# Start-up loads of the LSTM residual kernel: which engine issues the bias DMAs, and where in its stream

A Trainium2 kernel in raw Bass, reviewed for correctness before it was run.

## The reference

~~~python
import numpy as np
import jax
import jax.numpy as jnp
def _softmax(x, axis=-1):
    return jax.nn.softmax(x, axis=axis)
def _gelu(x):
    return jax.nn.gelu(x, approximate=True)
def _silu(x):
    return jax.nn.silu(x)
def _sigmoid(x):
    return jax.nn.sigmoid(x)
def _layernorm(x, axis=-1, eps=1e-05):
    m = jnp.mean(x, axis=axis, keepdims=True)
    v = jnp.var(x, axis=axis, keepdims=True)
    return (x - m) / jnp.sqrt(v + eps)
def _scatter_add(tgt, idx, src, axis=0):
    return tgt.at[idx].add(src)
def _segment_sum(src, seg, n):
    return jax.ops.segment_sum(src, seg, n)
kernel_name = 'mk_cond_resid_d1_seqx_r2_45fdf4'
def setup_inputs(seed: int=0):
    np.random.seed(seed)
    _w = jnp.asarray
    def _rec_inputs():
        import jax
        import jax.numpy as jnp
        _rk = jax.random.key(seed)
        x = -0.000125 + 0.9999 * jax.random.normal(jax.random.fold_in(_rk, 1), (32, 512, 512), jnp.float32)
        _lenS = 512 - jax.random.randint(jax.random.fold_in(_rk, 7), (32,), 0, max(1, 512 // 4) + 1, jnp.int32)
        _lenS2 = 512 - jax.random.randint(jax.random.fold_in(_rk, 8), (32,), 0, max(1, 512 // 4) + 1, jnp.int32)
        cond_1024 = -0.00493535 + 1.00056 * jax.random.normal(jax.random.fold_in(_rk, 11), (32, 512), jnp.float32)
        return (x, cond_1024)
    x, cond_1024 = _rec_inputs()
    def _L0_cond_setup():
        import jax, jax.numpy as jnp
        import numpy as np
        import math
        N, T, D, H = (64, 256, 512, 512)
        key = jax.random.key(seed)
        k1, k2, k3, k4 = jax.random.split(key, 4)
        x = jax.random.normal(k1, (N, T, D), dtype=jnp.float32)
        h0 = jax.random.normal(k2, (N, H), dtype=jnp.float32)
        Wx = jax.random.normal(k3, (D, 4 * H), dtype=jnp.float32) / math.sqrt(D)
        Wh = jax.random.normal(k4, (H, 4 * H), dtype=jnp.float32) / math.sqrt(H)
        b = jnp.zeros((4 * H,), dtype=jnp.float32)
        return {'x': x, 'h0': h0, 'Wx': Wx, 'Wh': Wh, 'b': b}
    _L0_cond_all = _L0_cond_setup()
    _L0_cond_in = {k: v for k, v in _L0_cond_all.items() if k in ('Wx', 'Wh', 'b')}
    del _L0_cond_all
    return {'x': x, 'cond_1024': cond_1024, 'L0_cond_Wx': _L0_cond_in['Wx'], 'L0_cond_Wh': _L0_cond_in['Wh'], 'L0_cond_b': _L0_cond_in['b']}
def reference(x, cond_1024, L0_cond_Wx, L0_cond_Wh, L0_cond_b):
    import jax
    import jax.numpy as jnp
    def _L0_cond_ref(x, h0, Wx, Wh, b):
        import jax, jax.numpy as jnp
        import numpy as np
        import math
        N, T, D, H = (64, 256, 512, 512)
        Hdim = h0.shape[1]
        c0 = jnp.zeros_like(h0)
        xW = jnp.einsum('ntd,dk->tnk', x, Wx) + b
        def step(carry, xw_t):
            prev_h, prev_c = carry
            a = xw_t + prev_h @ Wh
            i = jax.nn.sigmoid(a[:, :Hdim])
            f = jax.nn.sigmoid(a[:, Hdim:2 * Hdim])
            o = jax.nn.sigmoid(a[:, 2 * Hdim:3 * Hdim])
            g = jnp.tanh(a[:, 3 * Hdim:])
            next_c = f * prev_c + i * g
            next_h = o * jnp.tanh(next_c)
            return ((next_h, next_c), next_h)
        _, hs = jax.lax.scan(step, (h0, c0), xW)
        return jnp.transpose(hs, (1, 0, 2))
    x = x + _L0_cond_ref(x, cond_1024, L0_cond_Wx, L0_cond_Wh, L0_cond_b)
    return x
_drawn_inputs = setup_inputs
def setup_inputs(seed=0):
    import zlib
    import numpy as np
    out = dict(_drawn_inputs(seed))
    spreads = {'L0_cond_b': (0.0, 0.1)}
    factors = {}
    for name, (base, spread) in spreads.items():
        noise = np.random.default_rng([zlib.crc32(name.encode()), seed]).standard_normal(out[name].shape)
        drawn = base * np.exp(spread * noise) if base else spread * noise
        out[name] = jnp.asarray(drawn.astype(out[name].dtype))
    for name, factor in factors.items():
        out[name] = (out[name] * factor).astype(out[name].dtype)
    return out
~~~

## The kernel before

This version passed the check below.

~~~python
from contextlib import ExitStack
import concourse.bass as bass
from concourse import mybir
ALU = mybir.AluOpType
ACT = mybir.ActivationFunctionType
F32 = mybir.dt.float32
F16 = mybir.dt.float16
P = 128
GATES = 4
WSCALE = 64.0
BODY = 8
SLOTS = 4
ITEM_AHEAD = 6
XT_AHEAD = 10
def lstm_residual(nc, x, h0, w_x, w_h, bias, out):
    N, T, D = x.shape
    H = h0.shape[1]
    J = D // P
    assert D == H and J * N == P and w_x.shape[1] == GATES * H
    G = GATES * P
    GROUP = P // N
    assert GROUP == J and BODY == 2 * GROUP
    RING = BODY * SLOTS
    CHUNKS = T // BODY
    TAIL = 2 * BODY
    assert T % BODY == 0 and T >= 2 * RING and XT_AHEAD < TAIL
    X_DMA = 16 * J
    MOVE_DMA = 16
    UNSCALE = 1.0 / WSCALE
    x_v = [x[:, :, j * P:(j + 1) * P] for j in range(J)]
    out_v = [out[:, :, j * P:(j + 1) * P] for j in range(J)]
    w_v = [w.rearrange("(j k e) g -> k j e g", j=J, k=J)[k] for w in (w_x, w_h) for k in range(J)]
    with ExitStack() as ctx:
        def sb(name, shape, dt):
            return ctx.enter_context(nc.sbuf_tensor(name, shape, dt))
        def psum(name, shape, dt):
            return ctx.enter_context(nc.psum_tensor(name, shape, dt))
        def sem(name):
            return ctx.enter_context(nc.semaphore(name))
        w_hi = sb("w_hi", [P, 2, J, J, G], F16)
        w_lo = sb("w_lo", [P, 2, J, J, G], F16)
        w_raw = sb("w_raw", [P, 2 * J, GATES * H], F32)
        bias_raw = sb("bias_raw", [P, J, G], F32)
        bias_sc = sb("bias_sc", [P, J, G], F32)
        x_ring = sb("x_ring", [P, RING * P], F32)
        h0_raw = sb("h0_raw", [P, P], F32)
        x_parts = sb("x_parts", [P, 2, P], F16)
        xT = sb("xT", [P, 2, 2, J, N, GROUP], F16)
        xw_stage = sb("xw_stage", [P, 2, G], F32)
        xw = sb("xw", [P, 2, GROUP, G], F32)
        h_hi = sb("h_hi", [P, P], F16)
        h_lo = sb("h_lo", [P, P], F16)
        h_full = sb("h_full", [P, P], F32)
        hT_hi = sb("hT_hi", [P, P], F16)
        hT_lo = sb("hT_lo", [P, P], F16)
        i_f = sb("i_f", [P, 2 * P], F32)
        g_gate = sb("g_gate", [P, P], F32)
        o_gate = sb("o_gate", [P, P], F32)
        c_state = sb("c_state", [P, P], F32)
        i_g = sb("i_g", [P, P], F32)
        f_c = sb("f_c", [P, P], F32)
        tanh_c = sb("tanh_c", [P, P], F32)
        gates = [psum(f"gates{p}", [P, G], F32) for p in range(2)]
        xw_ps = [psum(f"xw_ps{p}", [P, G], F32) for p in range(2)]
        w_loaded = [sem(f"w_loaded{n}") for n in range(2 * J)]
        bias_loaded = sem("bias_loaded")
        h0_loaded = sem("h0_loaded")
        w_hi_ready = sem("w_hi_ready")
        w_lo_ready = sem("w_lo_ready")
        bias_ready = sem("bias_ready")
        banks_open = sem("banks_open")
        c_zeroed = sem("c_zeroed")
        x_loaded = sem("x_loaded")
        out_stored = sem("out_stored")
        x_hi_ready = sem("x_hi_ready")
        x_lo_ready = sem("x_lo_ready")
        xT_ready = sem("xT_ready")
        xw_in_psum = sem("xw_in_psum")
        xw_staged = sem("xw_staged")
        xw_moved = [sem(f"xw_moved{p}") for p in range(2)]
        seeded = sem("seeded")
        gates_ready = sem("gates_ready")
        if_ready = sem("if_ready")
        g_ready = sem("g_ready")
        o_ready = sem("o_ready")
        i_g_ready = sem("i_g_ready")
        c_ready = sem("c_ready")
        tanh_c_ready = sem("tanh_c_ready")
        h_hi_ready = sem("h_hi_ready")
        h_full_ready = sem("h_full_ready")
        h_lo_ready = sem("h_lo_ready")
        hT_hi_ready = sem("hT_hi_ready")
        hT_lo_ready = sem("hT_lo_ready")
        out_ready = sem("out_ready")
        block = ctx.enter_context(nc.Block())
        def steps(engine, step):
            with nc.Fori(0, T - TAIL, BODY, engines=(engine,), hint_back_edge=True) as t0:
                for s in range(BODY):
                    step(t0 + s, s, TAIL)
            for t in range(T - TAIL, T):
                step(t, t % BODY, T - 1 - t)
        @block.sync
        def _(sp):
            def in_ring(j, slot):
                rows = x_ring[j * N:(j + 1) * N, bass.ds(slot * (BODY * P), BODY * P)]
                return rows.rearrange("n (t f) -> n t f", f=P)
            def load(slot, t0):
                for j in range(J):
                    sp.dma_start(in_ring(j, slot), x_v[j][:, bass.ds(t0, BODY), :]).then_inc(x_loaded, 16)
            def store(slot, t0):
                for j in range(J):
                    sp.dma_start(out_v[j][:, bass.ds(t0, BODY), :], in_ring(j, slot)).then_inc(out_stored, 16)
            def move(m, m8):
                j, group = m8 % GROUP, m8 // GROUP
                sp.wait_ge(xw_staged, m + 1)
                sp.dma_start(xw[j * N:(j + 1) * N, group, :, :], xw_stage[:, m8 % 2, :]
                             ).then_inc(xw_moved[m8 % 2], MOVE_DMA)
            def chunk(c, first=False, moves=BODY, loads=True):
                slot = (c + (SLOTS - 1)) % SLOTS
                t_in, t_out = (c + (SLOTS - 1)) * BODY, (c - 1) * BODY
                if not isinstance(c, int):
                    slot, t_in, t_out = sp.snap(slot), sp.snap(t_in), sp.snap(t_out)
                for s in range(BODY):
                    if s < moves:
                        move(c * BODY + s + ITEM_AHEAD, (s + ITEM_AHEAD) % BODY)
                    if s == 3 and not first:
                        sp.wait_ge(out_ready, c * BODY)
                        store(slot, t_out)
                    if s == BODY - 1 and loads:
                        if not first:
                            sp.wait_ge(out_stored, c * X_DMA)
                        load(slot, t_in)
            load(0, 0)
            for n in range(J):
                sp.dma_start(w_raw[:, n, :], w_v[n]).then_inc(w_loaded[n], 16)
            for n in range(J, 2 * J):
                sp.dma_start(w_raw[:, n, :], w_v[n]).then_inc(w_loaded[n], 16)
            sp.wait_ge(x_loaded, X_DMA)
            load(1, BODY)
            sp.wait_ge(x_loaded, 2 * X_DMA)
            load(2, 2 * BODY)
            for m in range(ITEM_AHEAD):
                move(m, m)
            chunk(0, first=True)
            with sp.Fori(1, CHUNKS - (SLOTS - 1)) as c:
                chunk(c)
            for c in range(CHUNKS - (SLOTS - 1), CHUNKS - 1):
                chunk(c, loads=False)
            chunk(CHUNKS - 1, moves=BODY - ITEM_AHEAD, loads=False)
            sp.wait_ge(out_ready, T)
            store((CHUNKS - 1) % SLOTS, T - BODY)
            sp.wait_ge(out_stored, CHUNKS * X_DMA)
        @block.tensor
        def _(pe):
            def recur(parity, k, stationary, w, last=False):
                for j in range(J):
                    mm = nc.tensor.matmul(gates[parity][j * N:(j + 1) * N, :], stationary[:, k * N:(k + 1) * N],
                                          w[:, 1, k, j, :], start=False, stop=last, skip_group_check=True)
                return mm
            def project(m8):
                j, group = m8 % GROUP, m8 // GROUP
                products = [(k, 0, w_hi) for k in range(J)] + [(k, 0, w_lo) for k in range(J)] \
                    + [(k, 1, w_hi) for k in range(J)]
                for n, (k, part, w) in enumerate(products):
                    mm = nc.tensor.matmul(xw_ps[m8 % 2][:, :],
                                          xT[:, group, part, k, :, :].rearrange("f n r -> f (n r)"),
                                          w[:, 0, k, j, :], start=(n == 0), stop=(n == len(products) - 1))
                return mm
            def step(t, s, left):
                now = t + 1 if isinstance(t, int) else pe.snap(t + 1)
                pe.wait_ge(seeded, now)
                pe.wait_ge(hT_hi_ready, now)
                for k in range(J):
                    recur(s % 2, k, hT_hi, w_hi)
                for k in range(J):
                    recur(s % 2, k, hT_hi, w_lo)
                pe.wait_ge(hT_lo_ready, now)
                for k in range(J):
                    mm = recur(s % 2, k, hT_lo, w_hi, last=(k == J - 1))
                mm.then_inc(gates_ready, 1)
                if left >= ITEM_AHEAD:
                    m8 = (s + ITEM_AHEAD) % BODY
                    if m8 % GROUP == 0:
                        pe.wait_ge(xT_ready, t + (ITEM_AHEAD + GROUP))
                    project(m8).then_inc(xw_in_psum, 1)
            pe.wait_ge(w_hi_ready, 1)
            for p in range(2):
                mm = nc.tensor.matmul(gates[p][:, :], w_hi[:, 0, 0, 0, 0:P], w_hi[:, 0, 0, 0, :],
                                      start=True, stop=True)
            mm.then_inc(banks_open, 1)
            pe.wait_ge(w_lo_ready, J)
            for m in range(ITEM_AHEAD):
                if m % GROUP == 0:
                    pe.wait_ge(xT_ready, m + GROUP)
                if m >= 2:
                    pe.wait_ge(xw_staged, m - 1)
                project(m).then_inc(xw_in_psum, 1)
            pe.wait_ge(w_lo_ready, 2 * J)
            pe.wait_ge(xw_staged, ITEM_AHEAD)
            steps(mybir.EngineType.PE, step)
        @block.scalar
        def _(act):
            def seed(t, s):
                if s % GROUP == 0:
                    for p in range(2):
                        act.wait_ge(xw_moved[p], (t + GROUP) * (MOVE_DMA // 2))
                nc.scalar.activation(gates[s % 2][:, :], xw[:, s // GROUP, s % GROUP, :],
                                     ACT.Copy).then_inc(seeded, 1)
            def step(t, s, left):
                act.wait_ge(gates_ready, t + 1)
                bank = gates[s % 2]
                nc.scalar.activation(i_f[:, :], bank[:, 0:2 * P], ACT.Sigmoid,
                                     scale=UNSCALE).then_inc(if_ready, 1)
                nc.scalar.activation(g_gate[:, :], bank[:, 3 * P:4 * P], ACT.Tanh,
                                     scale=UNSCALE).then_inc(g_ready, 1)
                nc.scalar.activation(o_gate[:, :], bank[:, 2 * P:3 * P], ACT.Sigmoid,
                                     scale=UNSCALE).then_inc(o_ready, 1)
                act.wait_ge(c_ready, t + 1)
                nc.scalar.activation(tanh_c[:, :], c_state[:, :], ACT.Tanh).then_inc(tanh_c_ready, 1)
                if left >= 2:
                    act.wait_ge(o_ready, t + 1)
                    seed(t + 2, (s + 2) % BODY)
            def load_bias():
                for j in range(J):
                    src = bias.rearrange("(o g f) -> o g f", o=1, g=GATES)[:, :, j * P:(j + 1) * P]
                    act.dma_start(bias_raw[:, j, :].rearrange("p (g f) -> p g f", g=GATES),
                                  src.broadcast_to([P, GATES, P])).then_inc(bias_loaded, 16)
            def split_hi(n):
                act.wait_ge(w_loaded[n], 16)
                src = w_raw[:, n, :].rearrange("p (g j f) -> p j g f", g=GATES, j=J)
                dst = w_hi[:, n // J, n % J, :, :].rearrange("p j (g f) -> p j g f", g=GATES)
                for j in range(J):
                    a = nc.scalar.activation(dst[:, j, :, :], src[:, j, :, :], ACT.Copy, scale=WSCALE)
                a.then_inc(w_hi_ready, 1)
            act.dma_start(h0_raw[:, :], h0.rearrange("n (j f) -> j n f", j=J)).then_inc(h0_loaded, 16)
            act.preload_act_table_set("sigmoid_and_others")
            for n in range(J):
                split_hi(n)
                if n == 0:
                    load_bias()
            act.wait_ge(bias_loaded, 16 * J)
            nc.scalar.activation(bias_sc[:, :, :], bias_raw[:, :, :], ACT.Copy, scale=WSCALE).then_inc(bias_ready, 1)
            for n in range(J, 2 * J):
                split_hi(n)
            act.wait_ge(banks_open, 1)
            seed(0, 0)
            seed(1, 1)
            steps(mybir.EngineType.Activation, step)
        @block.vector
        def _(dve):
            def in_ring(t):
                return x_ring[:, bass.ds((t % RING) * P, P)]
            def prepare_x(t, s):
                count = t + 1 if isinstance(t, int) else dve.snap(t + 1)
                nc.vector.tensor_copy(x_parts[:, 0, :], in_ring(t)).then_inc(x_hi_ready, 1)
                dve.wait_ge(x_hi_ready, count)
                nc.vector.tensor_tensor(x_parts[:, 1, :], in_ring(t), x_parts[:, 0, :],
                                        ALU.subtract).then_inc(x_lo_ready, 1)
                dve.wait_ge(x_lo_ready, count)
                nc.vector.transpose(xT[:, s // GROUP, :, :, :, s % GROUP],
                                    x_parts[:, :, :].rearrange("p a (k n) -> p a k n", k=J)).then_inc(xT_ready, 1)
            def stage(m, m8):
                dve.wait_ge(xw_in_psum, m + 1)
                if not isinstance(m, int) or m >= 2:
                    dve.wait_ge(xw_moved[m8 % 2], (m - m8 % 2) * (MOVE_DMA // 2))
                nc.vector.tensor_tensor(xw_stage[:, m8 % 2, :], xw_ps[m8 % 2][:, :], bias_sc[:, m8 % GROUP, :],
                                        ALU.add).then_inc(xw_staged, 1)
            def transpose_h(ready, part, to, done, count):
                dve.wait_ge(ready, count)
                nc.vector.transpose(to[:, :], part[:, :]).then_inc(done, 1)
            def step(t, s, left):
                now = t + 1 if isinstance(t, int) else dve.snap(t + 1)
                dve.wait_ge(if_ready, now)
                nc.vector.tensor_tensor(f_c[:, :], i_f[:, P:2 * P], c_state[:, :], ALU.mult)
                dve.wait_ge(g_ready, now)
                nc.vector.tensor_tensor(i_g[:, :], i_f[:, 0:P], g_gate[:, :], ALU.mult).then_inc(i_g_ready, 1)
                dve.wait_ge(i_g_ready, now)
                nc.vector.tensor_tensor(c_state[:, :], i_g[:, :], f_c[:, :], ALU.add).then_inc(c_ready, 1)
                dve.wait_ge(tanh_c_ready, now)
                if left:
                    nc.vector.tensor_tensor(h_hi[:, :], o_gate[:, :], tanh_c[:, :],
                                            ALU.mult).then_inc(h_hi_ready, 1)
                    transpose_h(h_hi_ready, h_hi, hT_hi, hT_hi_ready, t + 2)
                nc.vector.tensor_tensor(h_full[:, :], o_gate[:, :], tanh_c[:, :],
                                        ALU.mult).then_inc(h_full_ready, 1)
                dve.wait_ge(h_full_ready, now)
                if left:
                    nc.vector.tensor_tensor(h_lo[:, :], h_full[:, :], h_hi[:, :],
                                            ALU.subtract).then_inc(h_lo_ready, 1)
                    transpose_h(h_lo_ready, h_lo, hT_lo, hT_lo_ready, t + 2)
                if left >= ITEM_AHEAD:
                    stage(t + ITEM_AHEAD, (s + ITEM_AHEAD) % BODY)
                if left >= XT_AHEAD:
                    if (s + XT_AHEAD) % BODY == 0:
                        dve.wait_ge(x_loaded, (t + (XT_AHEAD + BODY)) * (X_DMA // BODY))
                    prepare_x(t + XT_AHEAD, (s + XT_AHEAD) % BODY)
                nc.vector.tensor_tensor(in_ring(t), in_ring(t), h_full[:, :], ALU.add).then_inc(out_ready, 1)
            def split_lo(n):
                dve.wait_ge(w_hi_ready, n + 1)
                src = w_raw[:, n, :].rearrange("p (g j f) -> p j g f", g=GATES, j=J)
                hi = w_hi[:, n // J, n % J, :, :].rearrange("p j (g f) -> p j g f", g=GATES)
                lo = w_lo[:, n // J, n % J, :, :].rearrange("p j (g f) -> p j g f", g=GATES)
                for j in range(J):
                    v = nc.vector.scalar_tensor_tensor(out=lo[:, j, :, :], in0=src[:, j, :, :], scalar=WSCALE,
                                                       in1=hi[:, j, :, :], op0=ALU.mult, op1=ALU.subtract)
                v.then_inc(w_lo_ready, 1)
            nc.vector.memset(c_state[:, :], 0.0).then_inc(c_zeroed, 1)
            dve.wait_ge(h0_loaded, 16)
            nc.vector.tensor_copy(h_hi[:, :], h0_raw[:, :]).then_inc(h_hi_ready, 1)
            transpose_h(h_hi_ready, h_hi, hT_hi, hT_hi_ready, 1)
            nc.vector.tensor_tensor(h_lo[:, :], h0_raw[:, :], h_hi[:, :], ALU.subtract).then_inc(h_lo_ready, 1)
            transpose_h(h_lo_ready, h_lo, hT_lo, hT_lo_ready, 1)
            dve.wait_ge(x_loaded, X_DMA)
            for t in range(2 * GROUP):
                if t:
                    dve.wait_ge(xT_ready, t)
                prepare_x(t, t)
                if t >= GROUP:
                    split_lo(t - GROUP)
            dve.wait_ge(bias_ready, 1)
            for m in range(GROUP):
                stage(m, m)
                split_lo(J + m)
            dve.wait_ge(x_loaded, 2 * X_DMA)
            for t in range(BODY, XT_AHEAD):
                dve.wait_ge(xT_ready, t)
                prepare_x(t, t % BODY)
            for m in range(GROUP, ITEM_AHEAD):
                stage(m, m)
            dve.wait_ge(c_zeroed, 1)
            steps(mybir.EngineType.DVE, step)
_INS = ['x', 'cond_1024', 'L0_cond_Wx', 'L0_cond_Wh', 'L0_cond_b']
def kernel(**inputs):
    import numpy as _np
    import concourse.bacc as _bacc
    from concourse import mybir as _mybir
    from concourse.bass_utils import run_bass_kernel_spmd as _run
    nc = _bacc.Bacc("TRN2", target_bir_lowering=False, num_devices=1)
    arrays, args = {}, []
    for name in _INS:
        a = _np.ascontiguousarray(inputs[name])
        arrays[f"in_{name}_dram"] = a
        args.append(nc.dram_tensor(f"in_{name}_dram", a.shape, _mybir.dt.from_np(a.dtype), kind="ExternalInput").ap())
    o = nc.dram_tensor("out_0_dram", inputs['x'].shape, _mybir.dt.float32, kind="ExternalOutput").ap()
    lstm_residual(nc, *args, o)
    r = _run(nc, [arrays], core_ids=[0])
    return r.results[0]["out_0_dram"]
~~~

## The change

The four broadcast DMAs that fill `bias_raw` move from the Activation engine's stream to the sync engine's stream. They now sit between the loads of the `w_x` blocks and the loads of the `w_h` blocks. ACT is left with the `h0` load, the activation-table preload and the weight conversions, so it no longer spends issue time on DMAs between `split_hi(0)` and `split_hi(1)`. The semaphore, the scaling into `bias_sc` and all later uses stay as they were.

~~~diff
--- before.py
+++ after.py
@@ -132,8 +132,12 @@
                         load(slot, t_in)
             load(0, 0)
             for n in range(J):
                 sp.dma_start(w_raw[:, n, :], w_v[n]).then_inc(w_loaded[n], 16)
+            for j in range(J):
+                src = bias.rearrange("(o g f) -> o g f", o=1, g=GATES)[:, :, j * P:(j + 1) * P]
+                sp.dma_start(bias_raw[:, j, :].rearrange("p (g f) -> p g f", g=GATES),
+                             src.broadcast_to([P, GATES, P])).then_inc(bias_loaded, 16)
             for n in range(J, 2 * J):
                 sp.dma_start(w_raw[:, n, :], w_v[n]).then_inc(w_loaded[n], 16)
             sp.wait_ge(x_loaded, X_DMA)
             load(1, BODY)
@@ -219,13 +223,8 @@
                 nc.scalar.activation(tanh_c[:, :], c_state[:, :], ACT.Tanh).then_inc(tanh_c_ready, 1)
                 if left >= 2:
                     act.wait_ge(o_ready, t + 1)
                     seed(t + 2, (s + 2) % BODY)
-            def load_bias():
-                for j in range(J):
-                    src = bias.rearrange("(o g f) -> o g f", o=1, g=GATES)[:, :, j * P:(j + 1) * P]
-                    act.dma_start(bias_raw[:, j, :].rearrange("p (g f) -> p g f", g=GATES),
-                                  src.broadcast_to([P, GATES, P])).then_inc(bias_loaded, 16)
             def split_hi(n):
                 act.wait_ge(w_loaded[n], 16)
                 src = w_raw[:, n, :].rearrange("p (g j f) -> p j g f", g=GATES, j=J)
                 dst = w_hi[:, n // J, n % J, :, :].rearrange("p j (g f) -> p j g f", g=GATES)
@@ -235,10 +234,8 @@
             act.dma_start(h0_raw[:, :], h0.rearrange("n (j f) -> j n f", j=J)).then_inc(h0_loaded, 16)
             act.preload_act_table_set("sigmoid_and_others")
             for n in range(J):
                 split_hi(n)
-                if n == 0:
-                    load_bias()
             act.wait_ge(bias_loaded, 16 * J)
             nc.scalar.activation(bias_sc[:, :, :], bias_raw[:, :, :], ACT.Copy, scale=WSCALE).then_inc(bias_ready, 1)
             for n in range(J, 2 * J):
                 split_hi(n)
~~~

## The check

The check is the build for the chip, then a run in the instruction-level simulator with its race detector on. The run must end, and the outputs must be finite and agree with the reference within bounds. The ways it can end:

A. it passes
B. a data race: two accesses to the same memory (SBUF, PSUM or DRAM) that nothing orders, a PSUM bank conflict among them
C. a semaphore race: a wait that different increments can meet, or an increment or clear that is not ordered with a wait and can change what the wait sees
D. deadlock or hang: instructions wait on each other for ever, whether the build finds the cycle, the simulator stops, or the run times out
E. NaN or inf turns up in an output or on the way
F. wrong values: finite, but they differ from the reference by more than the check allows
G. a read of memory that was never written or still holds another tile's data, or an access out of bounds
H. the build refuses the kernel: no space, an operand or instruction that the hardware rules do not allow, or a check of the builder such as low-precision accumulation
I. the chip stops the program with an error

## The review, before the run

**Order of the bias data.** `bias_raw` is written only by the four moved DMAs, one `bias_raw[:, j, :]` slice each, so the writes are disjoint. Its only reader is the ACT copy into `bias_sc`, which follows `act.wait_ge(bias_loaded, 16 * J)`. Four DMAs at 16 give 64, and the wait asks for 64. No partial count is trusted and nothing else increments the semaphore. Issuer and waiter are now different engines, which the completion semaphore covers; the old code needed the same wait, because a DMA is asynchronous to its issuer. The Trainium skill's DMA page says the full increment means that all the data has landed.

**Lost ordering.** The old position after `split_hi(0)` put the bias DMAs behind `act.wait_ge(w_loaded[0], 16)`. Nothing used that order: the DMAs read only the DRAM input `bias` and write a buffer that has no earlier access. Removing it exposes no reuse.

**Deadlock.** Before the bias DMAs, SP issues `load(0, 0)` and four weight loads, with no wait in front. After them come four more weight loads, then `sp.wait_ge(x_loaded, X_DMA)`, which depends only on `load(0, 0)`. ACT's wait on 64 therefore always ends. `bias_ready` reaches 1, DVE passes `dve.wait_ge(bias_ready, 1)`, and `stage(0)` to `stage(3)` run. SP's first `move(0, 0)` waits on `xw_staged`, and every SP load behind that was issued earlier in SP's own stream; the `h0` load, also behind it, stands first in ACT's stream. No cycle appears.

**Queue load.** SP now issues 16 DMAs before its first wait instead of 12. Each bias DMA has 128 × 4 runs of 512 bytes, 512 in all. Spread over 16 engines that is 32 each plus the completion, against the 65,535 limit per engine that the skill's DMA page gives. The second weight half is delayed slightly, but each block has its own `w_loaded[n]`, waited at 16 by `split_hi(n)`.

**Operands.** The source is `[1, 4, 128]` broadcast to `[128, 4, 128]`; the destination is `[128, 512]` viewed as `[128, 4, 128]`. Both expressions are copied unchanged. SP and ACT are both HWDGE issuers, and there is no cast, since both sides are F32. The column slice `j * P:(j + 1) * P` still gives hidden block j in gate order, matching `bias_sc[:, m8 % GROUP, :]`.

**Python scope.** The new loop assigns `j` and `src` in the sync function. `in_ring` takes `j` as a parameter, and `load`, `store` and `move` bind their own, so no closure picks up the wrong value. `load_bias` has no remaining caller.

**x and output ring.** The `x_loaded` waits are untouched. `load(3)` is issued after `move(13)`, which needs `xw_staged >= 14`, so DVE has run `stage(13)` in step 7. DVE's wait for `(6 + 18) * 8 = 192` is in step 6, so that load's increments cannot meet it. Stores still precede reloads through `out_stored >= c * X_DMA`.

**Staging and PSUM.** `xw_moved` is split by parity and `stage` waits on its own parity. Step t's projection rewrites the `xw_ps` bank of item t + 4. That item was staged in DVE step t − 2, before the `hT_hi_ready` count that PE waits for. `gates` alternates banks, and `seed(t + 2)` follows the gate reads. The change touches none of this.

**Uninitialised reads and numerics.** All 4 × 512 columns of `bias_raw` are filled on 128 partitions. The arithmetic is identical, including the factor of 64 on the bias.

**Least trusted place.** The denser SP start-up burst deserves the least trust, because it shifts the timing of the first x, weight and move DMAs. Every consumer there waits on a full count, so the shift changes when things happen and not what they read.

A 96%, B 1%, C 1%, D 0.5%, E 0.2%, F 0.5%, G 0.3%, H 0.4%, I 0.1%

Forecast: A.

## The result

The version passed the check.

## Which parts matter

Each of these was run through the same check:

- the change without its part at lines 136 to 136 (from `for n in range(J, 2 * J):`) of the kernel before: deadlocked ("DeadlockException: Deadlock detected! / simulate(): machine quiescent with 52 timeline(s) still parked — deadlock: /   core 0 I-1865: parked on SemWait { wait: SyncWait { sync_type: semaphore, id: 108, ant_name: Some("bias_loaded"), wait_mode: sem_ge_imm, wait_value: Some(64), wait_reg: None }, receive_overhead_ns: 8 }")
- the change without its part at lines 223 to 227 (from `def load_bias():`) of the kernel before: passed the check

## Why

The change moves four DMAs and leaves their contract alone. `bias_raw` is filled by four transfers, each ending in `.then_inc(bias_loaded, 16)`. The one reader, the ACT copy into `bias_sc`, stands behind `act.wait_ge(bias_loaded, 16 * J)`. With J = 4 the sum of the increments and the awaited value are both 64, so the wait passes only when all four transfers have completed. That held with ACT as issuer and holds with SP, because the order comes from the semaphore and not from either engine's stream.

One of the runs with a part left out bears directly on this. Without the new loop in SP's stream, while ACT's call is still removed, the run deadlocked with "parked on SemWait" on `bias_loaded` and a wait value of 64. In code order the waiter is ACT, after `split_hi(0)` to `split_hi(3)` and before `split_hi(4)`. There is no holder: nothing in that variant increments the semaphore. So SP's loop is the only source of those 64 counts. The message prints one of 52 parked timelines. By reading, DVE stops at `dve.wait_ge(bias_ready, 1)`, PE at its first wait on `xw_staged`, and SP at the first `move`.

The other run kept the definition of `load_bias` and passed. A function that is never called emits nothing, so deleting the definition is tidying.

The riskiest choice is the place in SP's stream. SP's first `move` waits on `sp.wait_ge(xw_staged, m + 1)`. The first `xw_staged` increment comes from DVE's `stage(0, 0)`, after `dve.wait_ge(bias_ready, 1)`, and `bias_ready` comes from ACT after its wait on 64. The new loop stands before all of this, and before SP's first wait, `sp.wait_ge(x_loaded, X_DMA)`. Had it been put after `for m in range(ITEM_AHEAD):` with its `move(m, m)`, SP would wait for a bias that SP had yet to load. That is a cycle by reading; not run.

The other slip is to leave ACT's call in while adding SP's loop. Eight DMAs would then raise the semaphore to 128, a wait on 64 could be met by a mixture of both sets, and each slice of `bias_raw` would be written twice with nothing ordering the writes. This was not run.

The old place, behind `split_hi(0)`, put the bias DMAs after `w_loaded[0]`. Losing that order is harmless, since the DMAs read a DRAM input and write a buffer with no earlier access. The second half of the weights is issued four DMAs later, but each block has its own `w_loaded[n]`, and `split_hi(n)` waits for the full 16.

Values cannot change: both access patterns are copied unchanged, the dtype is F32 on both sides, and the scaling by `WSCALE` is untouched.

The evidence does not settle whether the move saves time, since no timing is shown. No variant with the loop elsewhere in SP's stream was run.

## On a chip

No chip run and no timing is shown, so whether the new issuer shortens the start-up on a chip is open. The Trainium skill's page "DMA: Bandwidth & Descriptors" says that DMAs from SP and ACT run on the same 16 DMA engines, and that issuing from several engines saves only the sequencer's issue time. That the order of `bias_raw` does not lean on timing rests on the code, which waits for the full 64.

## The review in hindsight

The forecast of a pass was right. Two steps decided it. The first was the count, "Four DMAs at 16 give 64, and the wait asks for 64", together with the remark that nothing else increments the semaphore. The run without SP's loop bears this out: the wait on 64 was then never met.

The second was the trace of SP's stream, which found no wait in front of the bias DMAs and placed `move(0, 0)` behind them. This rules out a cycle in which SP waits for bias data that SP has yet to load. The note that `load_bias` has no remaining caller ruled out doubled increments, and the run that kept the unused definition agrees that the definition itself does nothing.

There is no real flaw. The doubt it kept, about the denser burst at start-up, was rightly held to be a matter of timing and not of order.

## What to carry to other kernels

When a DMA is moved from one engine's stream to another's, add up the increments on its semaphore again and check that the old issue was removed and the new one added, both exactly once. Here, removing the old issue without adding the new one parked the consumer on its wait for ever. Then read the new stream from its start to the moved DMA and check that no wait on the way depends on that DMA's own data. For the reads that follow, a wait on the full completion count does not depend on which engine issued the transfer. What the old place ordered before the transfer, such as an earlier access to its destination, has to be checked separately.
